# A change to a kernel

A Trainium2 kernel in raw Bass. Each change is traced through the code before it is run; then its result is given, and at the end why.

## The inputs

From the reference program:

~~~python
kernel_name = 'mk_cond_resid_d4_seqx_r2_8e0f27'
~~~

The reference program's inputs, by name, type and shape:

~~~text
x: float32 [4, 1024, 512]
cond_1024: float32 [4, 512]
L0_cond_Wx: float32 [512, 512]
L0_cond_Wh: float32 [512, 512]
L0_cond_b: float32 [512]
L1_cond_conv_b: float32 [512]
L1_cond_Wp: float32 [512, 128]
L1_cond_bp: float32 [128]
L1_cond_Ws: float32 [512, 64]
L1_cond_bs: float32 [64]
L1_cond_A_log: float32 [64]
L1_cond_dt_log: float32 [64]
L1_cond_Wo: float32 [64, 512]
L1_cond_bo: float32 [512]
L2_cond_Wx: float32 [512, 2048]
L2_cond_Wh: float32 [512, 2048]
L2_cond_b: float32 [2048]
L3_cond_base_layer: float32 [512, 512]
L3_cond_w1: float32 [512, 512]
L3_cond_b1: float32 [512]
L3_cond_w2: float32 [512, 8192]
L3_cond_b2: float32 [8192]
L3_cond_ln_g: float32 [512]
L3_cond_ln_b: float32 [512]
~~~

## The kernel

This version passes the check below. Parts that the changes do not touch are left out, as marked.

~~~python
import numpy as np
import concourse.bass as bass
from concourse import mybir
from contextlib import ExitStack
F32 = mybir.dt.float32
F16 = mybir.dt.float16
U32 = mybir.dt.uint32
ALU = mybir.AluOpType
ACT = mybir.ActivationFunctionType
AX = mybir.AxisListType
RMAX = bass.bass_isa.ReduceOp.max
P = 128
NB, T, D = 4, 1024, 512
CT = 32
NCH = T // CT
TOK = NB * CT
KB = D // P
QC = 32
NQ = P // QC
G = 4
GB = G * KB
NS = 64
TAPS = 4
RANK = 8
LN_EPS = 1e-5
H_SCALE = 4096.0
R_SCALE = 8192.0
NH = 2
HB = KB // NH
HG = G * HB
HW = HG * QC
RW = KB * QC
LO = 16
XS = 2 * LO
PIECES = [(a, a + 4) for a in range(0, CT, 4)]
W2C = 2048
W2G = 2 * D * RANK // W2C
W2N = W2G * KB
WQ = W2C // NQ
DP = WQ // RANK
W2BUFS = 3
VROWS = 56
XT_STEP = 4
HALO_STEP = 14
OUT_STEPS = [5, 11, 28, 29]
OUT_FREE_STEP = 8
SSM_MMS = [("u", TAPS - 1, b) for b in range(KB)] + [(c, k, b) for c in "BC" for k in range(TAPS) for b in range(KB)]
SSM_CUTS = [0, 9, 18, 27, 36]
EXP_STEP = 2
SERIES_STEP = 3
CT_STEP = 5
L0_STEPS = [6, 7, 8, 10]
X1_STEP = 6
WO_STEP = 9
X2_STEP = 10
HOLD_STEPS = [30, 31]
HS = CT * NB // 2
HT = HS // 2
LOG1P = (1.9999999998028126, 0.66666679307440023, 0.39998690902876916, 0.28620722106320493, 0.21393250697162652, 0.24413067815745709)
ARRIVE_STEP = 20
L2_STEP = 12
W1_STEP = 1
GELU_STEP = 2
W2_STEPS = [5 + -(-5 * q // 4) for q in range(W2N)]
LMAX_STEP = 5
LMAX_W = 1024
LMAX_N = KB * G * D // LMAX_W
LSCALE_STEP = LMAX_STEP + LMAX_N
LSPLIT_STEP = LSCALE_STEP + 3
H0_STEPS = [LSPLIT_STEP + G * (k + 1) for k in range(KB)]
WPK_STEP = 3
CB_STEP = 9
SSM_PREP_STEP = CT - 1
LAYER_STEP = CT
FIRST_HOLD = 6
def chunk_work(i):
    return dict(rnn=0 <= i < NCH, l0=i >= 0 and i + 1 < NCH, l0_after=i >= 0 and i + 2 < NCH, mid=1 <= i <= NCH,
                lstm=2 <= i <= NCH + 1, out=3 <= i <= NCH + 2)
FIRST_FULL, LAST_FULL = 4, NCH - 3
assert (LAST_FULL + 1 - FIRST_FULL) % 2 == 0
HEAD = list(range(0, FIRST_FULL))
TAIL = list(range(LAST_FULL + 1, NCH + 3))
def resid_stack_kernel(nc, x, cond, l0_Wx, l0_Wh, l0_b, conv_b, Wp, bp, Ws, bs, A_log, dt_log, Wo, bo,
                       l2_Wx, l2_Wh, l2_b, base, w1, b1, w2, b2, ln_g, ln_b, out):
    ctx = ExitStack()
    with ctx:
        def sb(name, shape, dt=F32):
            return ctx.enter_context(nc.sbuf_tensor(name, shape, dt))
        def pb(name):
            return ctx.enter_context(nc.psum_tensor(name, [P, 512], F32))
        def sem(name):
            return ctx.enter_context(nc.semaphore(name))
        stage = sb("stage", [P, 3 * 2048])
        def reuse(at):
            return stage[:, at * KB * TOK:(at + 1) * KB * TOK]
        whl = sb("lstm_Wh_parts", [P, KB, NH, 2, NQ, HW], F16)
        whr = sb("rnn_Wh_parts", [P, KB, 2, NQ, RW], F16)
        wxl = sb("lstm_Wx", [P, KB, G * D])
        wxr = sb("rnn_Wx", [P, KB, D])
        wp = sb("ssm_Wp", [P, KB, 2 * NS])
        ws = sb("ssm_Ws", [P, KB, NS])
        layer = sb("layer_plus_2I", [P, NB, KB, D])
# ... lines 103 to 115 left out
        xscale_r = sb("rnn_in_scale", [P, 1])
        b_lsc = sb("b_lstm_scaled", [P, NH, G, HB])
        spt = sb("softplus_A_dt", [P, 2])
        decay = sb("decay", [P, CT])
        decay1 = sb("decay1", [P, 1])
# ... lines 121 to 129 left out
        def hidden(v):
            return v.rearrange("p (b t n) -> p b t n", b=KB, t=CT)
        HALO = TAPS - 1
# ... lines 133 to 137 left out
        x2 = sb("x2", [P, KB, CT, NB])
        x2s = [sb("x2_scaled_0", [P, KB, CT, NB])[:, :, :, :], hidden(reuse(2))]
        xl = [sb(f"lstm_in_{e}", [P, CT, GB, NB]) for e in range(2)]
        hl = sb("lstm_h_scaled", [P, KB, CT, NB])
        x3s = [sb("x3_scaled_0", [P, KB, CT, NB])[:, :, :, :], hidden(reuse(5))]
        orow = sb("out_rows", [P, D])
        hrs = sb("rnn_h_parts", [P, KB, LO + NB], F16)
        hls = sb("lstm_h_parts", [P, KB, LO + NB], F16)
        tr_r = [sb(f"rnn_sums_{e}", [P, KB, XS + NB]) for e in range(2)]
        tr = [[sb(f"lstm_sums_{h}{e}", [P, HG, XS + NB]) for e in range(2)] for h in range(NH)]
        gate = [sb(f"lstm_gates_2c{h}", [P, G + 1, HB * NB]) for h in range(NH)]
        cell = [t[:, G, :] for t in gate]
        prod = [sb(f"lstm_ig_fc{h}", [P, 2, HB * NB]) for h in range(NH)]
        o_s = [sb(f"lstm_o_scaled{h}", [P, HB * NB]) for h in range(NH)]
        tc = [sb(f"lstm_tanh_c{h}", [P, HB * NB]) for h in range(NH)]
        zabs, zmax, ez, den, rden, sr, qr, bt, ct, drive, pol_a, pol_b, st_ = [
            stage[:, 3 * 512 + HS * q:3 * 512 + HS * (q + 1)] for q in range(13)]
        wpk = stage[:, 6 * 512:10 * 512].rearrange("p (k b c) -> p k b c", k=TAPS, b=KB)
        wo2 = stage[:, 10 * 512:11 * 512]
        y = stage[:, 11 * 512:11 * 512 + TOK].rearrange("p (t n) -> p t n", n=NB)
        states = st_.rearrange("p (t n) -> p t n", n=2)
        st0 = sb("state0", [P, 2])
        spw = sb("softplus_work", [P, 9, 2])
        whl32 = wxl
        xl_flat = [t[:, :, :, :].rearrange("p t g n -> p (t g n)") for t in xl]
        w1s = xl_flat[1].rearrange("p (k n) -> p k n", k=KB)
        w2s = [layer[:, q, :, :].rearrange("p k d -> p (k d)") for q in range(W2BUFS)]
        whr32 = layer[:, W2BUFS - 1, :, :]
        xw = xl_flat[0].rearrange("p (e r a d) -> p e r a d", e=2, r=RANK, d=DP)
        xab = sb("x_a", [RANK, NB, D])
        xbb = xl_flat[1][0:RANK, :].rearrange("p (n d) -> p n d", n=NB)
        baseI = layer[:, NB - 1, :, :]
        crow, lnc, lnq = [t[0:NB, :, :, :].rearrange("p b t n -> p (b t n)") for t in (x2, x2s[0], x3s[0])]
        stat = sb("ln_stat", [NB, 8])
        aeT = sb("aeT", [P, KB, QC])
        hmT = sb("hmT", [P, KB, QC])
        hm_arg = sb("hm_arg", [P, KB, QC])
        psL0, psL1, psR, psOut, psX, psS, psA, psB = [pb(n) for n in
            ("ps_lstm0", "ps_lstm1", "ps_rnn", "ps_out", "ps_x", "ps_ssm", "ps_lstm_in_a", "ps_lstm_in_b")]
        psL = (psL0, psL1)
        arg_r = psR[:, RW:RW + KB * NB].rearrange("p (g n) -> p g n", n=NB)
        arg = [psL0[:, HW + h * HG * NB:HW + (h + 1) * HG * NB].rearrange("p (g n) -> p g n", n=NB) for h in range(NH)]
        psI = (psA, psB)
        d_rnnw, d_rnnx, d_x0, d_rows, d_crow, d_lstmw, d_w1, d_wx, d_ssm, d_xab, d_base, d_b2 = [sem(n) for n in
            ("d_rnnw", "d_rnnx", "d_x0", "d_rows", "d_crow", "d_lstmw", "d_w1", "d_wx", "d_ssm", "d_xab", "d_base", "d_b2")]
        d_w2 = [sem(f"d_w2_{q}") for q in range(W2BUFS)]
        q_id, q_vec, q_cleared = [sem(n) for n in ("q_id", "vec_chain", "cleared")]
        (rows_mm, x0_mm, x0_t, xr0_mm, rmax, rmax_all, r_scaled, r_hi, r_split, rnn_h0_mm, ln_var, ln_std, ln_rows, ln_mm, ln_t,
         w1_mm, hm_t, hm_ready, w2_mm, xw_ready, lmax_s, lmax_all, l_scaled, l_src, l_hi, l_split, lstm_h0_mm, ab_exp,
# ... lines 187 to 192 left out
        x_arrived = sem("x_arrived")
        go = {e: sem(f"go_{e}") for e in ("pe", "act", "vec", "pool")}
        names = [f"{n}{h}" for h in range(NH) for n in ("lstm_mm", "lstm_summed", "lstm_gated", "lstm_cell", "lstm_tanhc",
                                                        "lstm_h_ready", "lstm_in_ready")]
        names += ["rnn_mm", "rnn_x_filled", "rnn_summed", "rnn_tanh", "rnn_h_hi", "rnn_h_ready", "vec_done", "pool_done", "act_done",
                  "xT_mm", "xT_ready", "l0_mm", "l0_ready", "b_mm", "c_mm", "exp_ready", "ct_ready", "y_ready", "wo_mm",
                  "x2_ready", "l2_mm", "l2_ready", "out_mm", "out_ready", "out_stored", "x1_ready", "x3_ready", "next_x_arrived"]
        sets = [{n: sem(f"{n}_{e}") for n in names} for e in range(2)]
# ... lines 201 to 206 left out
        def rows(w):
            return w.rearrange("(k p) n -> p k n", p=P)
        def pipeline(eng, body):
            for i in HEAD:
                body(i, i % 2, i, chunk_work(i), chunk_work(i - 1))
            with nc.Fori(FIRST_FULL, LAST_FULL, 2, engines=[eng.engine], hint_back_edge=True, head_slot={eng.engine: 0}) as i:
                for h in range(2):
                    body(i + h, (FIRST_FULL + h) % 2, None, chunk_work(FIRST_FULL + h), chunk_work(FIRST_FULL + 1))
            for i in TAIL:
                body(i, i % 2, i, chunk_work(i), chunk_work(i - 1))
        def next_chunk(eng, name):
            eng.wait_ge(go[name], 1)
            eng.sem_clear(go[name])
        @block.sync
        def _(sp):
            x_v = x.rearrange("n (i t) d -> i n t d", t=CT)
            out_v = out.rearrange("n (i t) d -> i n t d", t=CT)
            def load_w2(q):
                g, k = q // KB, q % KB
                sp.dma_start(w2s[q % W2BUFS], w2[P * k:P * (k + 1), W2C * g:W2C * (g + 1)]).then_inc(d_w2[q % W2BUFS], 16)
            sp.dma_start(xrow[:, :], x_v[0]).then_inc(d_x0, 16)
            sp.dma_start(whr32, rows(l0_Wh)).then_inc(d_rnnw, 16)
            sp.dma_start(wxr[:, :, :], rows(l0_Wx)).then_inc(d_rnnx, 16)
            sp.wait_ge(d_rows, 16 * 12)
            sp.dma_start(w1s, rows(w1)).then_inc(d_w1, 16)
            sp.dma_start(wp[:, :, :], rows(Wp)).then_inc(d_ssm, 16)
            sp.dma_start(ws[:, :, :], rows(Ws)).then_inc(d_ssm, 16)
            for h in range(2):
                sp.dma_start(wo2[NS * h:NS * (h + 1), :], Wo[:, :]).then_inc(d_ssm, 16)
            sp.dma_start(whl32[:, :, :], rows(l2_Wh)).then_inc(d_lstmw, 16)
            for q in range(W2BUFS - 1):
                load_w2(q)
            def body(i, par, known, w, p):
                S, S_last = sets[par], sets[1 - par]
                if known == 1:
                    sp.wait_ge(l_split, NH * KB * G)
                    sp.wait_ge(lstm_h0_mm, KB)
                    sp.dma_start(wxl[:, :, :], rows(l2_Wx)).then_inc(d_wx, 16)
                if w["l0_after"]:
                    sp.wait_ge(S["xT_mm"], 1)
                    sp.dma_start(xrow[:, :], x_v[i + 2]).then_inc(S["next_x_arrived"], 16)
                if known == 0:
                    sp.wait_ge(r_split, KB)
                    sp.wait_ge(rnn_h0_mm, 1)
                    for q in range(W2BUFS - 1, W2N):
                        if q >= W2BUFS:
                            sp.wait_ge(w2_mm, q - W2BUFS + 1)
                        load_w2(q)
                    sp.dma_start(baseI, rows(base)).then_inc(d_base, 16)
                    sp.wait_ge(w1_mm, 1)
                    for e, dst in ((0, xab[:, :, :]), (1, xbb)):
                        sp.wait_ge(xw_ready, W2G // 2 * (e + 1))
                        for q in range(NQ):
                            for n in range(NB):
                                sp.dma_start(dst[:, n, :].rearrange("r (a q d) -> r a q d", q=NQ, d=DP)[:, :, q, :],
                                             xw[QC * q + n:QC * q + n + 1, e, :, :, :]).then_inc(d_xab, 16)
                if p["out"]:
                    sp.wait_ge(S_last["out_stored"], 16 * NB)
                sp.wait_ge(arrive, 4)
                sp.sem_clear(set_range[1 - par])
                sp.sem_clear(arrive)
                for e in go.values():
                    sp.sem_inc(e, 1)
                if w["out"]:
                    sp.wait_ge(S["out_ready"], 1)
                    for n in range(NB):
                        sp.dma_start(out_v[i - 3, n], orow[CT * n:CT * (n + 1), :]).then_inc(S["out_stored"], 16)
            pipeline(sp, body)
            sp.wait_ge(sets[TAIL[-1] % 2]["out_stored"], 16 * NB)
        @block.gpsimd
        def _(pool):
            nc.gpsimd.memset(ident[:, :], 0.0).then_inc(q_id, 1)
            pool.wait_ge(q_id, 1)
            nc.gpsimd.affine_select(out=ident[:, :], in_=ident[:, :], compare_op=ALU.not_equal, fill=1.0, base=0,
                                    pattern=[[-1, P]], channel_multiplier=1).then_inc(q_id, 1)
            pool.wait_ge(q_id, 2)
            nc.gpsimd.memset(y, 0.0).then_inc(q_id, 1)
            pool.wait_ge(q_id, 3)
            pool.wait_ge(rmax, 1)
            nc.gpsimd.partition_all_reduce(wmaxa[:, 0:1], wmax[:, 0:1], P, RMAX).then_inc(rmax_all, 1)
            def body(_i, par, known, w, p):
                S, S_last = sets[par], sets[1 - par]
                n = [0]
                def step(ins):
                    n[0] += 1
                    ins.then_inc(S["pool_done"], 1)
                    pool.wait_ge(S["pool_done"], n[0])
                Q = nc.gpsimd
                def fill(s):
                    for h in range(NH):
                        if s >= 2:
                            pool.wait_ge(S[f"lstm_summed{h}"], s - 1)
                        elif p["lstm"]:
                            pool.wait_ge(S_last[f"lstm_summed{h}"], CT - 1 + s)
                        Q.tensor_copy(tr[h][s % 2][:, :, XS:XS + NB],
                                      xl[par][:, s, h * HG:(h + 1) * HG, :]).then_inc(S[f"lstm_in_ready{h}"], 1)
                def fill_rnn(s):
                    if s >= 2:
                        pool.wait_ge(S["rnn_summed"], s - 1)
                    else:
                        if p["rnn"]:
                            pool.wait_ge(S_last["rnn_summed"], CT - 1 + s)
                        if s == 0 and p["l0"]:
                            pool.wait_ge(S_last["l0_ready"], KB)
                        if s == 0 and known == 0:
                            pool.wait_ge(x0_t, 1 + KB)
                    Q.tensor_copy(tr_r[s % 2][:, :, XS:XS + NB], xr[par][:, :, s, :]).then_inc(S["rnn_x_filled"], 1)
                def x1_piece(a, z, par=par, S=S):
                    pool.wait_ge(S["rnn_tanh"], z)
                    Q.tensor_tensor(x1T[par][:, :, HALO + a:HALO + z, :], xT[par][:, :, a:z, :], hr[:, :, a:z, :], ALU.add
                                    ).then_inc(S["x1_ready"], 1)
                def x3_piece(a, z, par=par, S=S):
                    for h in range(NH):
                        pool.wait_ge(S[f"lstm_h_ready{h}"], z)
                    Q.tensor_tensor(x3s[par][:, :, a:z, :], x2s[par][:, :, a:z, :], hl[:, :, a:z, :], ALU.add
                                    ).then_inc(S["x3_ready"], 1)
                if w["lstm"]:
                    pool.wait_ge(S_last["l2_ready"], GB)
                if w["rnn"]:
                    fill_rnn(0)
# ... lines 327 to 334 left out
                for s in range(CT):
# ... lines 336 to 341 left out
                    if w["rnn"] and w["mid"] and s == HALO_STEP:
                        pool.wait_ge(S_last["x1_ready"], len(PIECES))
                        step(Q.tensor_copy(x1T[par][:, :, 0:HALO, :], x1T[1 - par][:, :, CT:CT + HALO, :]))
                    for a, z in PIECES:
                        if w["rnn"] and s == z:
                            if w["lstm"]:
                                pool.wait_ge(S["lstm_mm0"], s + 1)
                            x1_piece(a, z)
                        if w["lstm"] and s == z + 1:
                            pool.wait_ge(S["lstm_mm0"], s + 1)
                            x3_piece(a, z)
                next_chunk(pool, "pool")
            pipeline(pool, body)
        @block.scalar
        def _(act):
# ... lines 357 to 365 left out
            act.dma_start(vrow[52:56, :], row(ln_b, P)).then_inc(d_rows, 16)
            act.dma_start(nrow[0:2, :], row(bp, NS)).then_inc(d_rows, 16)
            act.dma_start(nrow[2:3, :], row(bs, NS)).then_inc(d_rows, 16)
            act.dma_start(nrow[3:4, :], row(A_log, NS)).then_inc(d_rows, 16)
            act.dma_start(nrow[4:5, :], row(dt_log, NS)).then_inc(d_rows, 16)
            act.dma_start(b2r[:, :], row(b2, WQ)).then_inc(d_b2, 16)
            act.wait_ge(ln_var, 1)
            nc.scalar.activation(stat[:, 3:4], stat[:, 2:3], ACT.Sqrt).then_inc(ln_std, 1)
            act.wait_ge(x0_mm, 1)
            nc.scalar.activation(xT[0].rearrange("p b t n -> p b n t"),
                                 psX[:, :].rearrange("p (b n t) -> p b n t", b=KB, n=NB), ACT.Identity).then_inc(x0_t, 1)
            act.dma_start(xrow[:, :], x.rearrange("n (i t) d -> i n t d", t=CT)[1]).then_inc(x_arrived, 16)
            nc.scalar.activation(stat[:, 6:7], stat[:, 2:3], ACT.Tanh).then_inc(ln_std, 1)
# ... lines 379 to 391 left out
            A = nc.scalar
            def body(_i, par, known, w, p):
                S, S_last = sets[par], sets[1 - par]
                def hidden_layer():
                    act.wait_ge(hm_t, 1)
                    for m in range(KB):
                        A.activation(hmT[:, m, 0:NB], hm_arg[:, m, 0:NB], ACT.Gelu, bias=b1T[:, m:m + 1]).then_inc(hm_ready, 1)
                def low_rank_rows(g):
                    act.wait_ge(w2_mm, KB * (g + 1))
                    A.activation(xw[:, g // (W2G // 2), :, g % (W2G // 2), :],
                                 (psB, psOut)[g % 2][:, 0:WQ].rearrange("p (d r) -> p r d", r=RANK), ACT.Copy).then_inc(xw_ready, 1)
                def lstm_weights(u):
                    k, g = u // G, u % G
                    src = whl32[:, k, g * D:(g + 1) * D]
                    if u == 0:
                        act.wait_ge(l_scaled, 1)
                    A.activation(src, src, ACT.Identity, scale=lgate[:, g // (G - 1):g // (G - 1) + 1]).then_inc(l_src, 1)
                    act.wait_ge(l_src, u + 1)
                    for h in range(NH):
                        A.activation(whl[:, k, h, 0, :, g * HB * QC:(g + 1) * HB * QC].rearrange("p j (b c) -> p j b c", b=HB),
                                     src.rearrange("p (h b j c) -> p h j b c", h=NH, b=HB, j=NQ)[:, h], ACT.Copy).then_inc(l_hi, 1)
                def gates(h, s):
                    act.wait_ge(S[f"lstm_summed{h}"], s + 1)
                    A.activation(gate[h][:, 0:G, :].rearrange("p g q -> p (g q)"), psL0[:, HW + h * HG * NB:HW + (h + 1) * HG * NB],
                                 ACT.Tanh, scale=gate_scale).then_inc(S[f"lstm_gated{h}"], 1)
                def out_gate(h, s):
                    act.wait_ge(S[f"lstm_gated{h}"], s + 1)
                    A.activation(o_s[h][:, :], gate[h][:, 2, :], ACT.Copy, scale=H_SCALE, bias=H_SCALE)
                def tanh_cell(h, s):
                    act.wait_ge(S[f"lstm_cell{h}"], s + 1)
                    A.activation(tc[h][:, :], cell[h], ACT.Tanh, scale=0.5).then_inc(S[f"lstm_tanhc{h}"], 1)
                for s in range(CT):
# ... lines 424 to 437 left out
                    if known == 0:
# ... lines 439 to 444 left out
                        if WPK_STEP <= s < WPK_STEP + TAPS * KB // 2:
                            if s == WPK_STEP:
                                act.wait_ge(d_ssm, 16 * 4)
                            for u in range(2 * (s - WPK_STEP), 2 * (s - WPK_STEP + 1)):
                                k, b = u // KB, u % KB
# ... lines 450 to 467 left out
                    if w["mid"]:
                        if s == EXP_STEP:
                            act.wait_ge(S["b_mm"], 1)
                            A.activation(zabs, psS[:, 0:HS], ACT.Abs, bias=b_BC[:, 0:1]).then_inc(S["act_done"], 1)
                            act.wait_ge(S["act_done"], 1)
                            A.activation(ez, zabs, ACT.Exp, scale=-1.0).then_inc(S["exp_ready"], 1)
                        if s == EXP_STEP + 1:
                            A.activation(zmax, psS[:, 0:HS], ACT.Relu, bias=b_BC[:, 0:1]).then_inc(S["exp_ready"], 1)
                        if s == CT_STEP:
                            act.wait_ge(S["c_mm"], 1)
                            A.activation(ct, psB[:, 0:HS], ACT.Tanh, bias=b_BC[:, 1:2]).then_inc(S["ct_ready"], 1)
                        if X2_STEP <= s < X2_STEP + 2:
                            act.wait_ge(S["wo_mm"], 1)
# ... lines 481 to 505 left out
        def _(vec):
            n = [0]
            def prep(ins, wait=True):
                n[0] += 1
                ins.then_inc(q_vec, 1)
                if wait:
                    vec.wait_ge(q_vec, n[0])
            V = nc.vector
            CLEAR = [hrs[:, :, :], hls[:, :, :], cell[0], cell[1], st0[:, :], x1T[0][:, :, :, :], psL0[:, :], psL1[:, :], psR[:, :],
# ... lines 515 to 528 left out
            def scales(e, hs):
                prep(V.tensor_scalar(wpow[:, e:e + 1], wmaxa[:, e:e + 1], 1e-18, None, ALU.max))
                prep(V.tensor_scalar(wpow[:, e:e + 1].bitcast(U32), wpow[:, e:e + 1].bitcast(U32), 0x7F800000, None, ALU.bitwise_and))
                prep(V.tensor_scalar(wscale[:, e:e + 1].bitcast(U32), wpow[:, e:e + 1].bitcast(U32), 0x7F800000, None, ALU.bitwise_xor))
                prep(V.tensor_scalar(wscale[:, e:e + 1], wscale[:, e:e + 1], 4096.0, None, ALU.mult), wait=False)
                prep(V.tensor_scalar(unscale[:, e:e + 1], wpow[:, e:e + 1], 0.5 / 4096.0 / hs, None, ALU.mult))
            vec.wait_ge(rows_mm, 3)
            prep(V.tensor_copy(vecT[:, :], psS[:, 0:VROWS]), wait=False)
            prep(V.tensor_copy(nvec[:, :], psS[:, VROWS:VROWS + 5]))
            vec.wait_ge(rmax_all, 1)
# ... lines 539 to 542 left out
            V.tensor_scalar(b_rsc[:, :], b_rnn, xscale_r[:, :], None, ALU.mult).then_inc(r_scaled, 1)
            prep(V.tensor_scalar(cond_l[:, :, 0:NB], condT, 2 * H_SCALE, None, ALU.mult), wait=False)
            vec.wait_ge(ln_std, 1)
            prep(V.reciprocal(stat[:, 5:6], stat[:, 3:4]))
# ... lines 547 to 559 left out
            def prepare(r):
# ... lines 561 to 578 left out
                if r == LSCALE_STEP + 2:
                    prep(V.tensor_scalar(lgate[:, 0:1], wscale[:, 1:2], 0.25, None, ALU.mult), wait=False)
                    V.tensor_scalar(lgate[:, 1:2], wscale[:, 1:2], 0.5, None, ALU.mult).then_inc(l_scaled, 1)
                    vec.wait_ge(l_scaled, 1)
                    prep(V.tensor_scalar(xscale[:, 1:2], wscale[:, 1:2], H_SCALE, None, ALU.mult), wait=False)
                    prep(V.tensor_scalar(xscale[:, 0:1], wscale[:, 1:2], 0.5 * H_SCALE, None, ALU.mult))
                    for g in range(G):
                        prep(V.tensor_scalar(b_lsc[:, :, g, :], b_lstm[:, g * KB:(g + 1) * KB].rearrange("p (h b) -> p h b", h=NH),
                                             xscale[:, g // (G - 1):g // (G - 1) + 1], None, ALU.mult), wait=(g == G - 1))
                if LSPLIT_STEP < r <= LSPLIT_STEP + KB * G:
# ... lines 589 to 591 left out
                    hi0, lo0, hi1, lo1 = [whl[:, k, h, e, :, g * HB * QC:(g + 1) * HB * QC].rearrange("p j (b c) -> p j b c", b=HB)
                                          for h in range(NH) for e in range(2)]
                    vec.wait_ge(l_hi, NH * u + 1)
                    V.tensor_tensor(lo0, s4[:, 0], hi0, ALU.subtract).then_inc(l_split, 1)
                    vec.wait_ge(l_hi, NH * u + 2)
                    V.tensor_tensor(lo1, s4[:, 1], hi1, ALU.subtract).then_inc(l_split, 1)
                if r == CB_STEP + 1:
                    vec.wait_ge(cb_mm, 1)
                    V.tensor_tensor(b_BC[:, :], nvec[:, 0:2], psL0[:, 0:2], ALU.add).then_inc(cb_ready, 1)
                if SSM_PREP_STEP <= r < SSM_PREP_STEP + 4:
                    a_exp, a_max, a_den, a_s, a_q, a_0, a_1 = [spw[:, q, :] for q in range(1, 8)]
                    if r == SSM_PREP_STEP:
                        vec.wait_ge(ab_exp, 2)
                        prep(V.tensor_scalar(a_max, ab, 0.0, None, ALU.max), wait=False)
                        prep(V.tensor_scalar(a_den, a_exp, 2.0, None, ALU.add))
                        prep(V.reciprocal(a_den, a_den))
# ... lines 608 to 617 left out
                    if r == SSM_PREP_STEP + 3:
                        prep(V.tensor_tensor(spt[:, :], a_1, a_max, ALU.add))
                        prep(V.tensor_tensor(decay1[:, :], spt[:, 0:1], spt[:, 1:2], ALU.mult))
                        prep(V.tensor_scalar(decay1[:, :], decay1[:, :], -1.0, 1.0, ALU.mult, ALU.add))
                        prep(V.memset(decay[:, :], 1.0))
                        V.tensor_scalar(decay[:, :], decay[:, :], decay1[:, :], None, ALU.mult).then_inc(ssm_consts, 1)
                if r == LAYER_STEP:
                    vec.wait_ge(d_base, 16)
                    vec.wait_ge(q_id, 2)
                    for b in range(KB):
                        d = baseI[:, b, P * b:P * (b + 1)]
                        prep(V.scalar_tensor_tensor(out=d, in0=ident[:, :], scalar=2.0, in1=d, op0=ALU.mult, op1=ALU.add), wait=(b == KB - 1))
                if r > LAYER_STEP and (r - LAYER_STEP) % 2 == 1:
                    u = (r - LAYER_STEP) // 2
                    vec.wait_ge(layer_mm, u + 1)
                    V.tensor_tensor(layer[:, u // KB, u % KB, :], psOut[:, :], baseI[:, u % KB, :], ALU.add
                                    ).then_inc(layer_ready, 1)
            def body(_i, par, known, w, p):
                S, S_last = sets[par], sets[1 - par]
                n = [0]
                def mark(ins):
                    n[0] += 1
                    ins.then_inc(S["vec_done"], 1)
                    return n[0]
                def half(t, h):
                    return t[:, h * HB:(h + 1) * HB]
                def transpose(h, s):
                    if known == 2 and s == 0:
                        vec.wait_ge(lstm_h0_mm, KB)
                    if s == 0:
                        vec.wait_ge(S[f"lstm_in_ready{h}"], 1)
                    vec.wait_ge(S[f"lstm_mm{h}"], s + 1)
                    return mark(V.transpose(tr[h][s % 2][:, :, 0:QC], psL[h][:, 0:HW].rearrange("p (g c) -> p g c", c=QC)))
                def reduce(h, s, at):
                    vec.wait_ge(S["vec_done"], at)
                    three = tr[h][s % 2][:, :, :].rearrange("p g (s n) -> p g s n", n=NB)[:, :, 0:XS // NB + 1:LO // NB, :]
                    V.tensor_reduce(arg[h], three.rearrange("p g s n -> p g n s"), AX.X, ALU.add
                                    ).then_inc(S[f"lstm_summed{h}"], 1)
                def products(h, s):
                    vec.wait_ge(S[f"lstm_gated{h}"], s + 1)
                    return mark(V.scalar_tensor_tensor(out=prod[h][:, :, :], in0=gate[h][:, 0:2, :], scalar=1.0,
                                                       in1=gate[h][:, G - 1:G + 1, :], op0=ALU.add, op1=ALU.mult))
                def new_cell(h, at):
                    vec.wait_ge(S["vec_done"], at)
                    V.scalar_tensor_tensor(out=cell[h], in0=prod[h][:, 1, :], scalar=0.5, in1=prod[h][:, 0, :],
                                           op0=ALU.mult, op1=ALU.add).then_inc(S[f"lstm_cell{h}"], 1)
                def next_x_filled(h, s):
                    if s + 1 < CT:
                        vec.wait_ge(S[f"lstm_in_ready{h}"], s + 2)
                def tanh_done(h, s):
                    vec.wait_ge(S[f"lstm_tanhc{h}"], s + 1)
                o3 = [t[:, :].rearrange("p (b n) -> p b n", b=HB) for t in o_s]
                t3 = [t[:, :].rearrange("p (b n) -> p b n", b=HB) for t in tc]
                def h_part(h, s):
                    return mark(V.tensor_tensor(half(hl, h)[:, :, s, :], o3[h], t3[h], ALU.mult))
                def hi_part(h):
                    return mark(V.tensor_tensor(half(hls, h)[:, :, 0:NB], o3[h], t3[h], ALU.mult))
                def lo_part(h, s, at):
                    vec.wait_ge(S["vec_done"], at)
                    V.tensor_tensor(half(hls, h)[:, :, LO:LO + NB], half(hl, h)[:, :, s, :], half(hls, h)[:, :, 0:NB], ALU.subtract
                                    ).then_inc(S[f"lstm_h_ready{h}"], 1)
                def ssm_stage(s, part):
# ... lines 680 to 685 left out
                    if s == SERIES_STEP + 1 and part == 0:
                        m_den[0] = mark(V.reciprocal(rden[:, HT:HS], den[:, HT:HS]))
                    if s == SERIES_STEP + 1 and part == 2:
                        vec.wait_ge(S["vec_done"], m_den[0])
# ... lines 690 to 700 left out
                    if s == SERIES_STEP + 3 and part == 2:
                        series(pol_a, pol_b, LOG1P[1], qr)
                        series(pol_b, pol_a, LOG1P[0], sr)
                    if s == SERIES_STEP + 4 and part == 0:
                        vec.wait_ge(S["exp_ready"], 2)
                        vec.wait_ge(S["vec_done"], m_p[0])
                        m_p[0] = mark(V.tensor_tensor(bt, pol_b, zmax, ALU.add))
                    if s == SERIES_STEP + 4 and part == 2:
                        vec.wait_ge(S["vec_done"], m_p[0])
                        at = mark(V.scalar_tensor_tensor(out=drive, in0=psS[:, HS:2 * HS], scalar=b_u, in1=bt, op0=ALU.add, op1=ALU.mult))
                        vec.wait_ge(S["vec_done"], at)
                        scan(0)
                    if s == SERIES_STEP + 5 and part == 0:
                        m_p[0] = scan(1)
                    if s == SERIES_STEP + 5 and part == 2:
                        vec.wait_ge(S["vec_done"], m_p[0])
                        vec.wait_ge(S["ct_ready"], 1)
                        mark(V.tensor_copy(st0[:, :], states[:, CT - 1, :]))
                        if known == 1:
                            vec.wait_ge(q_id, 3)
                        for h in range(2):
                            own = slice(NS * h, NS * (h + 1))
                            V.scalar_tensor_tensor(out=y[own, :, 2 * h:2 * h + 2], in0=states[own], scalar=spt[own, 1:2],
                                                   in1=ct.rearrange("p (t n) -> p t n", n=2)[own], op0=ALU.mult, op1=ALU.mult
                                                   ).then_inc(S["y_ready"], 1)
                def series(out_, in_, c, x_):
                    vec.wait_ge(S["vec_done"], m_p[0])
                    m_p[0] = mark(V.scalar_tensor_tensor(out=out_, in0=in_, scalar=c, in1=x_, op0=ALU.add, op1=ALU.mult))
                def scan(j):
                    dv = drive.rearrange("p (t n) -> p t n", n=2)
                    return mark(V.tensor_tensor_scan(states[:, :, j], decay[:, :], dv[:, :, j], st0[:, j:j + 1], ALU.mult, ALU.add))
                m_den, m_q, m_p = [0], [0], [0]
                def transpose_rnn(s):
                    if known == 0 and s == 0:
                        vec.wait_ge(rnn_h0_mm, 1)
                    vec.wait_ge(S["rnn_x_filled"], s + 1)
                    vec.wait_ge(S["rnn_mm"], s + 1)
                    return mark(V.transpose(tr_r[s % 2][:, :, 0:QC], psR[:, 0:RW].rearrange("p (g c) -> p g c", c=QC)))
                def reduce_rnn(s, at):
                    vec.wait_ge(S["vec_done"], at)
                    three = tr_r[s % 2][:, :, :].rearrange("p g (s n) -> p g s n", n=NB)[:, :, 0:XS // NB + 1:LO // NB, :]
                    V.tensor_reduce(arg_r, three.rearrange("p g s n -> p g n s"), AX.X, ALU.add).then_inc(S["rnn_summed"], 1)
                def rnn_hi(S_, s):
                    vec.wait_ge(S_["rnn_tanh"], s + 1)
                    V.tensor_scalar(hrs[:, :, 0:NB], hr[:, :, s, :], R_SCALE, None, ALU.mult).then_inc(S_["rnn_h_hi"], 1)
                def rnn_lo(S_, s):
                    vec.wait_ge(S_["rnn_h_hi"], s + 1)
                    V.scalar_tensor_tensor(out=hrs[:, :, LO:LO + NB], in0=hr[:, :, s, :], scalar=R_SCALE, in1=hrs[:, :, 0:NB],
                                           op0=ALU.mult, op1=ALU.subtract).then_inc(S_["rnn_h_ready"], 1)
                carried = w["rnn"] and p["lstm"]
                if carried:
                    rnn_hi(S_last, CT - 1)
                for s in range(CT):
                    if s == ARRIVE_STEP:
                        vec.sem_inc(arrive, 1)
                    if w["mid"] and not w["lstm"]:
                        ssm_stage(s, 0)
                    if w["lstm"]:
                        at = transpose(0, s)
                        if s == 0 and carried:
                            rnn_lo(S_last, CT - 1)
                        reduce(0, s, at)
                        at = transpose(1, s)
                        p_at = products(0, s)
                        reduce(1, s, at)
                        new_cell(0, p_at)
                        if w["rnn"]:
                            r_at = transpose_rnn(s)
                        p_at = products(1, s)
# ... lines 770 to 787 left out
                    if w["mid"]:
                        ssm_stage(s, 2)
                    if w["rnn"] and (s + 1 < CT or not w["lstm"]):
                        rnn_hi(S, s)
                        rnn_lo(S, s)
                    if known in (0, 1):
                        prepare(CT * known + s)
                next_chunk(vec, "vec")
            pipeline(vec, body)
        @block.tensor
        def _(pe):
            mm = nc.tensor.matmul
            def hold(n, bank=psS):
                for _ in range(n):
                    mm(bank[:, 3 * TOK:4 * TOK], ident[:, :], ident[:, :], start=True, stop=True)
            pe.wait_ge(q_id, 2)
            hold(FIRST_HOLD, psOut)
            pe.wait_ge(d_x0, 16)
# ... lines 806 to 808 left out
            pe.wait_ge(d_rows, 16 * 12)
            mm(psS[:, 0:VROWS], vrow[:, :], ident[0:VROWS, 0:VROWS], start=True, stop=True).then_inc(rows_mm, 1)
            for h in range(2):
                mm(psS[NS * h:NS * (h + 1), VROWS:VROWS + 5], nrow[:, :], ident[0:5, 0:5], start=True, stop=True,
                   tile_position=(0, NS * h)).then_inc(rows_mm, 1)
            hold(FIRST_HOLD, psOut)
            pe.wait_ge(x0_t, 1)
# ... lines 816 to 825 left out
            def light(r):
                s = r % CT
                if r < CT:
                    return (r > 0 and s not in (XT_STEP, CB_STEP) and r not in W2_STEPS and r not in H0_STEPS
                            and s not in L0_STEPS)
                return s == X2_STEP + 1
            def prepare(r):
# ... lines 833 to 859 left out
                if r == CB_STEP:
                    pe.wait_ge(d_ssm, 16 * 4)
                    for c in range(2):
                        for b in range(KB):
# ... lines 864 to 867 left out
                if r == LSCALE_STEP:
                    pe.wait_ge(lmax_s, 1)
                    mm(psL1[0:1, 0:P], wmax[:, 1:2], ident[:, :], start=True, stop=True).then_inc(lmax_row, 1)
                if r == LSCALE_STEP + 1:
                    pe.wait_ge(lmax_top, 1)
                    mm(psL1[:, P:P + 1], ident[0:1, 0:1].to_broadcast([1, P]), wmaxa[0:1, 1:2], start=True, stop=True).then_inc(lmax_all, 1)
                if r in H0_STEPS:
                    k = H0_STEPS.index(r)
# ... lines 876 to 885 left out
                if r >= LAYER_STEP and (r - LAYER_STEP) % 2 == 0:
# ... lines 887 to 892 left out
                    w_ = xab[:, u // KB, P * (u % KB):P * (u % KB + 1)]
                    mm(psOut[:, :], w_, xbb[:, u // KB, :], start=True, stop=True).then_inc(layer_mm, 1)
            def body(_i, par, known, w, p):
                S, S_last = sets[par], sets[1 - par]
                for s in range(CT):
# ... lines 898 to 903 left out
                        def products(h, k, parts=(0, 1)):
                            for e in parts:
                                for j in range(NQ):
                                    ins = mm(psL[h][QC * j:QC * j + LO + NB, 0:HW], hls[:, k, :], whl[:, k, h, e, j, :],
                                             start=(k == 0 and e == 0), stop=(k == KB - 1 and e == 1), tile_position=(0, QC * j))
                            return ins
# ... lines 910 to 970 left out
                    if w["mid"] and s < len(SSM_CUTS) - 1:
                        if s == 0:
                            pe.wait_ge(S_last["x1_ready"], len(PIECES))
                            if known == 1:
                                pe.wait_ge(wpk_ready, TAPS * KB)
                            if p["mid"]:
                                pe.wait_ge(S_last["l2_ready"], GB)
                        for q in range(SSM_CUTS[s], SSM_CUTS[s + 1]):
                            c, k, b = SSM_MMS[q]
                            w_ = dict(u=ws[:, b, :], B=wpk[:, k, b, 0:NS], C=wpk[:, k, b, NS:2 * NS])[c]
                            first, end = (b == 0, b == KB - 1) if c == "u" else (k == 0 and b == 0, k == TAPS - 1 and b == KB - 1)
                            for h in range(2):
                                o_ = dict(u=psS[NS * h:NS * (h + 1), HS:2 * HS], B=psS[NS * h:NS * (h + 1), 0:HS],
                                          C=psB[NS * h:NS * (h + 1), 0:HS])[c]
                                last = mm(o_.rearrange("p (t n) -> p t n", n=2), w_, x1T[1 - par][:, b, k:k + CT, 2 * h:2 * h + 2],
                                          start=first, stop=end, tile_position=(0, NS * h))
                            if end and c == "B":
                                last.then_inc(S["b_mm"], 1)
                            if end and c == "C":
                                last.then_inc(S["c_mm"], 1)
                    if w["l0"] and s in L0_STEPS:
# ... lines 992 to 994 left out
                        if m == 1 and w["mid"]:
                            pe.wait_ge(S["ct_ready"], 1)
                        if m >= 2:
                            pe.wait_ge(S["l0_ready"], m - 1)
                        for k in range(KB):
                            last = rnn_in(mm, wxr, xT[1 - par], (psA, psX if known == 0 else psB)[m % 2], m, k)
                        last.then_inc(S["l0_mm"], 1)
                    if w["mid"] and X1_STEP <= s < X1_STEP + KB:
                        b = s - X1_STEP
                        if b == 0 and w["l0"]:
                            pe.wait_ge(S["xT_ready"], 1)
                        mm(psX[:, TOK * b:TOK * (b + 1)], ident[:, :], x1T[1 - par][:, b, HALO:HALO + CT, :].rearrange("p t n -> p (t n)"),
                           start=(b == 0), stop=False)
                    if s in HOLD_STEPS and known != 1:
                        hold(3)
                    elif known in (0, 1) and light(CT * known + s):
                        hold(3)
                    if w["mid"] and s == WO_STEP:
                        pe.wait_ge(S["y_ready"], 2)
                        for b in range(KB):
                            last = mm(psX[:, TOK * b:TOK * (b + 1)], wo2[:, P * b:P * (b + 1)], y.rearrange("p t n -> p (t n)"),
                                      start=False, stop=(b == KB - 1))
                        last.then_inc(S["wo_mm"], 1)
                    if w["mid"] and L2_STEP <= s < L2_STEP + GB:
                        u = s - L2_STEP
                        g, b = u // KB, u % KB
                        if u == 0:
                            if known == 1:
                                pe.wait_ge(d_wx, 16)
                            pe.wait_ge(S["x2_ready"], KB)
                            if w["l0"]:
                                pe.wait_ge(S["l0_ready"], KB)
                        if u >= 2:
                            pe.wait_ge(S["l2_ready"], u - 1)
                        for k in range(KB):
                            w_ = wxl[:, k, g * D + P * b:g * D + P * (b + 1)]
                            last = mm(psI[b % 2][:, TOK * b:TOK * (b + 1)], w_, x2[:, k, :, :].rearrange("p t n -> p (t n)"),
                                      start=(k == 0), stop=(k == KB - 1))
                        last.then_inc(S["l2_mm"], 1)
                next_chunk(pe, "pe")
            pipeline(pe, body)
def x_transpose(mm, xrow, psX, ident, b):
    w_ = xrow[:, P * b:P * (b + 1)]
    return mm(psX[:, TOK * b:TOK * (b + 1)], w_, ident[:, :], start=True, stop=True)
def rnn_in(mm, wxr, xT, psI, m, k):
    w_ = wxr[:, k, P * m:P * (m + 1)]
    return mm(psI[:, TOK * m:TOK * (m + 1)], w_, xT[:, k, :, :].rearrange("p t n -> p (t n)"),
              start=(k == 0), stop=(k == KB - 1))
N_CLEAR = 13
_INS = ['x', 'cond_1024', 'L0_cond_Wx', 'L0_cond_Wh', 'L0_cond_b', 'L1_cond_conv_b', 'L1_cond_Wp', 'L1_cond_bp',
# ... lines 1045 to 1047 left out
def kernel(**inputs):
    import concourse.bacc as bacc
    from concourse.bass_utils import run_bass_kernel_spmd
    nc = bacc.Bacc("TRN2", target_bir_lowering=False, num_devices=1)
    arrays, args = {}, []
    for name in _INS:
        a = np.ascontiguousarray(inputs[name])
        arrays[f"in_{name}"] = a
        args.append(nc.dram_tensor(f"in_{name}", a.shape, mybir.dt.from_np(a.dtype), kind="ExternalInput").ap())
    out = nc.dram_tensor("out_0", (NB, T, D), F32, kind="ExternalOutput").ap()
# ... lines 1058 to 1061 left out
~~~

## The check

Each version is built for the chip and then run in the instruction-level simulator with its race detector on. The run must end, and the outputs must be finite and agree with the reference within bounds. A version can fail by a data race, a semaphore race, a deadlock, NaN or inf, wrong values, a read of memory that it has not written, or a refusal by the build. The simulator fills memory that was never written with NaN and refuses most reads of bytes that still belong to an earlier tile.

## Change 1, to the kernel above

~~~diff
--- before.py
+++ after.py
@@ -42,18 +42,18 @@
 VROWS = 56
 XT_STEP = 4
 HALO_STEP = 14
-OUT_STEPS = [5, 11, 28, 29]
+OUT_STEPS = [11, 28, 29, 30]
 OUT_FREE_STEP = 8
 SSM_MMS = [("u", TAPS - 1, b) for b in range(KB)] + [(c, k, b) for c in "BC" for k in range(TAPS) for b in range(KB)]
-SSM_CUTS = [0, 9, 18, 27, 36]
+SSM_CUTS = [0, 8, 16, 24, 32, 32, 36]
 EXP_STEP = 2
 SERIES_STEP = 3
-CT_STEP = 5
+CT_STEP = 6
 L0_STEPS = [6, 7, 8, 10]
 X1_STEP = 6
 WO_STEP = 9
 X2_STEP = 10
-HOLD_STEPS = [30, 31]
+HOLD_STEPS = [31]
 HS = CT * NB // 2
 HT = HS // 2
 LOG1P = (1.9999999998028126, 0.66666679307440023, 0.39998690902876916, 0.28620722106320493, 0.21393250697162652, 0.24413067815745709)
@@ -153,9 +153,9 @@
         zabs, zmax, ez, den, rden, sr, qr, bt, ct, drive, pol_a, pol_b, st_ = [
             stage[:, 3 * 512 + HS * q:3 * 512 + HS * (q + 1)] for q in range(13)]
         wpk = stage[:, 6 * 512:10 * 512].rearrange("p (k b c) -> p k b c", k=TAPS, b=KB)
-        wo2 = stage[:, 10 * 512:11 * 512]
-        y = stage[:, 11 * 512:11 * 512 + TOK].rearrange("p (t n) -> p t n", n=NB)
+        y = stage[:, 11 * 512:11 * 512 + HS]
         states = st_.rearrange("p (t n) -> p t n", n=2)
+        wo_pad = sb("ssm_Wo_by_half", [P, 2, D])
         st0 = sb("state0", [P, 2])
         spw = sb("softplus_work", [P, 9, 2])
         whl32 = wxl
@@ -231,8 +231,9 @@
             sp.dma_start(w1s, rows(w1)).then_inc(d_w1, 16)
             sp.dma_start(wp[:, :, :], rows(Wp)).then_inc(d_ssm, 16)
             sp.dma_start(ws[:, :, :], rows(Ws)).then_inc(d_ssm, 16)
+            sp.wait_ge(q_id, 3)
             for h in range(2):
-                sp.dma_start(wo2[NS * h:NS * (h + 1), :], Wo[:, :]).then_inc(d_ssm, 16)
+                sp.dma_start(wo_pad[NS * h:NS * (h + 1), h, :], Wo[:, :]).then_inc(d_ssm, 16)
             sp.dma_start(whl32[:, :, :], rows(l2_Wh)).then_inc(d_lstmw, 16)
             for q in range(W2BUFS - 1):
                 load_w2(q)
@@ -280,7 +281,7 @@
             nc.gpsimd.affine_select(out=ident[:, :], in_=ident[:, :], compare_op=ALU.not_equal, fill=1.0, base=0,
                                     pattern=[[-1, P]], channel_multiplier=1).then_inc(q_id, 1)
             pool.wait_ge(q_id, 2)
-            nc.gpsimd.memset(y, 0.0).then_inc(q_id, 1)
+            nc.gpsimd.memset(wo_pad[:, :, :], 0.0).then_inc(q_id, 1)
             pool.wait_ge(q_id, 3)
             pool.wait_ge(rmax, 1)
             nc.gpsimd.partition_all_reduce(wmaxa[:, 0:1], wmax[:, 0:1], P, RMAX).then_inc(rmax_all, 1)
@@ -644,8 +645,6 @@
                 def transpose(h, s):
                     if known == 2 and s == 0:
                         vec.wait_ge(lstm_h0_mm, KB)
-                    if s == 0:
-                        vec.wait_ge(S[f"lstm_in_ready{h}"], 1)
                     vec.wait_ge(S[f"lstm_mm{h}"], s + 1)
                     return mark(V.transpose(tr[h][s % 2][:, :, 0:QC], psL[h][:, 0:HW].rearrange("p (g c) -> p g c", c=QC)))
                 def reduce(h, s, at):
@@ -716,13 +715,8 @@
                         vec.wait_ge(S["vec_done"], m_p[0])
                         vec.wait_ge(S["ct_ready"], 1)
                         mark(V.tensor_copy(st0[:, :], states[:, CT - 1, :]))
-                        if known == 1:
-                            vec.wait_ge(q_id, 3)
-                        for h in range(2):
-                            own = slice(NS * h, NS * (h + 1))
-                            V.scalar_tensor_tensor(out=y[own, :, 2 * h:2 * h + 2], in0=states[own], scalar=spt[own, 1:2],
-                                                   in1=ct.rearrange("p (t n) -> p t n", n=2)[own], op0=ALU.mult, op1=ALU.mult
-                                                   ).then_inc(S["y_ready"], 1)
+                        V.scalar_tensor_tensor(out=y, in0=st_, scalar=spt[:, 1:2], in1=ct, op0=ALU.mult, op1=ALU.mult
+                                               ).then_inc(S["y_ready"], 1)
                 def series(out_, in_, c, x_):
                     vec.wait_ge(S["vec_done"], m_p[0])
                     m_p[0] = mark(V.scalar_tensor_tensor(out=out_, in0=in_, scalar=c, in1=x_, op0=ALU.add, op1=ALU.mult))
@@ -748,6 +742,9 @@
                     V.scalar_tensor_tensor(out=hrs[:, :, LO:LO + NB], in0=hr[:, :, s, :], scalar=R_SCALE, in1=hrs[:, :, 0:NB],
                                            op0=ALU.mult, op1=ALU.subtract).then_inc(S_["rnn_h_ready"], 1)
                 carried = w["rnn"] and p["lstm"]
+                if w["lstm"]:
+                    for h in range(NH):
+                        vec.wait_ge(S[f"lstm_in_ready{h}"], 1)
                 if carried:
                     rnn_hi(S_last, CT - 1)
                 for s in range(CT):
@@ -1010,10 +1007,12 @@
                     elif known in (0, 1) and light(CT * known + s):
                         hold(3)
                     if w["mid"] and s == WO_STEP:
-                        pe.wait_ge(S["y_ready"], 2)
+                        pe.wait_ge(S["y_ready"], 1)
                         for b in range(KB):
-                            last = mm(psX[:, TOK * b:TOK * (b + 1)], wo2[:, P * b:P * (b + 1)], y.rearrange("p t n -> p (t n)"),
-                                      start=False, stop=(b == KB - 1))
+                            o_ = psX[:, TOK * b:TOK * (b + 1)].rearrange("p (t n) -> p t n", n=NB)
+                            for h in range(2):
+                                last = mm(o_[:, :, 2 * h:2 * h + 2], wo_pad[:, h, P * b:P * (b + 1)],
+                                          y.rearrange("p (t n) -> p t n", n=2), start=False, stop=(b == KB - 1 and h == 1))
                         last.then_inc(S["wo_mm"], 1)
                     if w["mid"] and L2_STEP <= s < L2_STEP + GB:
                         u = s - L2_STEP
~~~

### Trace

1. The diff, hunk by hunk.
 - `OUT_STEPS` becomes 11, 28, 29, 30. `SSM_CUTS` gets six intervals. `CT_STEP` goes from 5 to 6. `HOLD_STEPS` keeps 31. Banks touched: psOut, psS, psB.
 - `wo2` goes, and `y` shrinks to `[P, HS]` in `stage`. `wo_pad` `[P, 2, D]` is new.
 - sync waits for `q_id` 3, then loads Wo twice into `wo_pad`.
 - gpsimd zeroes `wo_pad` instead of `y`.
 - The `lstm_in_ready{h}` waits move from `transpose` to the start of the vector body.
 - One vector operation writes all of `y`; `y_ready` is incremented once.
 - PE waits for `y_ready` 1 and issues two matmuls per block into strided psX columns.

2. `SSM_CUTS`. `SSM_MMS` holds 4 u, 16 B and 16 C entries. Steps 0 to 5 take 0-7, 8-15, 16-23, 24-31, none, and 32-35. Every entry is issued once. The last B is index 19, in step 2, where it also was before (18-26), so `b_mm` still meets ACT at `EXP_STEP` 2. In the empty step 4 `last` is not read inside the loop. The last C, index 35, is issued in step 5.

3. Does the later C close a cycle with ACT? ACT at s=6 waits `c_mm` 1, which PE's step 5 gives. The recurrent work PE prints ahead of it needs hidden values of step 4, hence ACT gates of step 4, which ACT has issued before its s=6. PE then waits `ct_ready` at m == 1, s=7, given by ACT's s=6. The vector engine waits `ct_ready` in s=8. Each wait points to an earlier step, so no cycle shows.

4. psB as a bank. C writes it in steps 2 to 5, and PE's s=0 wait for `S_last["l2_ready"]` of GB covers the earlier L2 readers. ACT reads psB after `c_mm`. PE's next psB writer is L0 m=1 at s=7, behind `ct_ready`; m=0 at s=6 uses psA. The bank has no unordered pair. In chunk 0 psX replaces psB and `mid` is false. Low-rank rows finish early: `W2_STEPS` ends at 5+19=24 of chunk 0.

5. psS. B and u finish by step 2. The vector engine reads u columns 64:128 at s=7, and PE's holds write columns 384:512 of the same bank, where different columns would still collide. In the steady loop the only hold is now s=31, after PE waited `y_ready` at s=9, which follows the u read on the in-order vector queue. Chunk 1's light hold is at s=11, also after it. Chunk 0's step 30 still holds through `light(30)`, since H0 steps are 20, 24, 28 and 32.

6. `OUT_STEPS`. There are still four entries. Is x3s overwritten before PE's step 30 reads it? In the next body the pool writes that buffer first at s=5, after `lstm_mm0` reaches 6; PE issues that after the previous step 30, and the Trainium skill's TensorE page says matmuls start and complete in program order. Moving the first use from 5 to 11 stays ahead of the arrival step 20 used on the vector side. The PE output matmuls, the psOut evacuation and the use of `OUT_FREE_STEP` are left out; nothing is concluded from them.

7. `wo_pad`. gpsimd increments `q_id` at ident memset, affine_select and the `wo_pad` memset, each awaited, with no outside dependency before the third. Sync's `q_id` 3 is therefore reachable, and the only increment that can make it 3 is the memset's. The two DMAs then write rows 0:64 of slot 0 and rows 64:128 of slot 1; the other halves stay zero. `d_ssm` still totals 4 transfers: wp, ws and two Wo. PE waits `d_ssm` 64 at `CB_STEP` in chunk 0, before the first read in chunk 1. Zeros and weights are both ordered before it.

8. Space. `wo_pad` costs 2*512*4 = 4096 bytes per partition, while the freed `wo2` lies inside `stage` and returns nothing. Large printed tensors: stage 24576, whl 32768, whr 8192, wxl 32768, wxr 8192, layer 32768, xl 16384, xab 8192, with smaller ones about 185600 bytes. Hidden allocations (ident, xT, xr, x1T, hr, xrow and others) are not printed in full, so the total cannot be formed. The limit by the Trainium skill's SBUF page is about 208 KiB, 212992 bytes; this remains a modest risk.

9. `y`. It spans stage 5632:5696; wpk ends at 5120 and the work tiles at 1536+13*64=2368. The printed views overlap nothing. `st_`, `ct` and `y` are all 128 by 64, t-major with two batches. The operation replaces two half-partition ones with the same `spt` scalar, and all operands start at partition 0. `st_` comes from scans 0 and 1: the `vec_done` wait covers scan(1), whose count includes the earlier scan(0). Every partition is written, so the removed memset and its `q_id` wait are not needed, and zero weights meet finite values.

10. The write-after-read on `y`. PE's previous matmuls feed `wo_mm`, then x2, then PE's own wait on `x2_ready` at s=12, before its next chunk. The vector write at s=8 of the next body needs `ct_ready`, which comes from PE's later C matmuls. The order holds.

11. The Wo product. For b=0, h=0 the output is psX columns t*4+0..1, 32 by 2; the moving `y` is 32 by 2; weights are 128 by 128. With h=1 it is columns t*4+2..3. Half h of the partitions holds batches 2h and 2h+1, and the zero half removes the other. b=3 is the same with columns 384:512. The identity matmuls ran first, with start only at b=0, so all written bits are set and `start=False` adds. The strided columns set and use only addressed bits. `y_ready` reaches exactly 1 and the wait asks for 1. The last matmul is b=3, h=1, and carries `wo_mm`.

12. The moved waits. Does waiting before `rnn_hi(S_last, CT - 1)` block the pool? `fill(0)` waits only previous-body values: `lstm_summed` 31 and, before it, among others `l2_ready` and `fill_rnn(0)`'s `rnn_summed` 31 and `l0_ready`. None needs this body's `rnn_hi`. Lines 327 to 334 are left out, so the place of `fill(0)` is not seen. Both `lstm_in_ready` waits still precede the first reduce, and later fills stay guarded by `next_x_filled`.

13. Weighing. No printed line yields a fault. The riskiest new access is PE's read of `wo_pad` halves with full-partition `y`, closed by `sp.wait_ge(q_id, 3)`, the `d_ssm` wait and `y_ready`. The residual risks are the unseen output path at step 30 and the 4 KiB of space. The forecast is a pass.

Verdict before the run: it passes the check (chance of passing: 77 in 100).

### Result

The version passed the check. It also gave the right result on a Trainium2 chip.

## Why change 1 passed

A near version failed with a data race:

~~~text
PsumBankConflict: PSUM bank conflict (core 0): PE WRITE(ps_x) and the earlier PE WRITE(ps_x) both use PSUM bank 4, partitions 0-31, and nothing orders them: the earlier instruction is PE instruction #1667 and engine PE is only synchronized with PE instructions through #1627. PSUM collision: two Tensor Engine matmuls from different row tiles (stationary operands at SBUF partitions 0 and 64, tiling mode 64x128) write the same PSUM bank quadrant (partitions 0-127 and 0-127) without ordering. The PE array runs different row tiles of one tiling mode concurrently; on trn2 this is NRT error 1004 (PSUM_COLLISION) at 4 or more fp32 columns per matmul and silently wrong sums at 1-2 columns.
[cut]
~~~

From that version to this one:

~~~diff
--- before.py
+++ after.py
@@ -154,7 +154,7 @@
             stage[:, 3 * 512 + HS * q:3 * 512 + HS * (q + 1)] for q in range(13)]
         wpk = stage[:, 6 * 512:10 * 512].rearrange("p (k b c) -> p k b c", k=TAPS, b=KB)
-        wo2 = stage[:, 10 * 512:11 * 512]
         y = stage[:, 11 * 512:11 * 512 + HS]
         states = st_.rearrange("p (t n) -> p t n", n=2)
+        wo_pad = sb("ssm_Wo_by_half", [P, 2, D])
         st0 = sb("state0", [P, 2])
         spw = sb("softplus_work", [P, 9, 2])
@@ -232,6 +232,7 @@
             sp.dma_start(wp[:, :, :], rows(Wp)).then_inc(d_ssm, 16)
             sp.dma_start(ws[:, :, :], rows(Ws)).then_inc(d_ssm, 16)
+            sp.wait_ge(q_id, 3)
             for h in range(2):
-                sp.dma_start(wo2[NS * h:NS * (h + 1), :], Wo[:, :]).then_inc(d_ssm, 16)
+                sp.dma_start(wo_pad[NS * h:NS * (h + 1), h, :], Wo[:, :]).then_inc(d_ssm, 16)
             sp.dma_start(whl32[:, :, :], rows(l2_Wh)).then_inc(d_lstmw, 16)
             for q in range(W2BUFS - 1):
@@ -281,4 +282,6 @@
                                     pattern=[[-1, P]], channel_multiplier=1).then_inc(q_id, 1)
             pool.wait_ge(q_id, 2)
+            nc.gpsimd.memset(wo_pad[:, :, :], 0.0).then_inc(q_id, 1)
+            pool.wait_ge(q_id, 3)
             pool.wait_ge(rmax, 1)
             nc.gpsimd.partition_all_reduce(wmaxa[:, 0:1], wmax[:, 0:1], P, RMAX).then_inc(rmax_all, 1)
@@ -1009,8 +1012,6 @@
                             o_ = psX[:, TOK * b:TOK * (b + 1)].rearrange("p (t n) -> p t n", n=NB)
                             for h in range(2):
-                                own = slice(NS * h, NS * (h + 1))
-                                last = mm(o_[:, :, 2 * h:2 * h + 2], wo2[own, P * b:P * (b + 1)],
-                                          y[own].rearrange("p (t n) -> p t n", n=2),
-                                          start=False, stop=(b == KB - 1), tile_position=(NS * h, 0))
+                                last = mm(o_[:, :, 2 * h:2 * h + 2], wo_pad[:, h, P * b:P * (b + 1)],
+                                          y.rearrange("p (t n) -> p t n", n=2), start=False, stop=(b == KB - 1 and h == 1))
                         last.then_inc(S["wo_mm"], 1)
                     if w["mid"] and L2_STEP <= s < L2_STEP + GB:
~~~

The place that could most easily have broken is the Wo product, where two matmuls per block write psX. The version keeps both on full-height operands: `wo_pad[:, h, P * b:P * (b + 1)]` and the whole of `y` have 128 partitions, so no two matmuls there come from different row tiles. The unwanted half is removed by zeros: `nc.gpsimd.memset(wo_pad[:, :, :], 0.0)` increments `q_id`, sync waits `q_id` 3, and only then do the two DMAs fill rows 0 to 63 of slot 0 and rows 64 to 127 of slot 1. PE waits `d_ssm` 64 before use.

The near version sliced `wo2[own, ...]` and `y[own]` with `tile_position=(NS * h, 0)`. Its message names row tiles at SBUF partitions 0 and 64, mode 64x128, writing ps_x, bank 4, unordered. That the pair is two consecutive `h` matmuls is likely; the message gives only #1667 for the earlier one. Disjoint columns did not help.

The rule, stated by the message and by the Trainium skill's PSUM page: different row tiles of one tiling mode may not write one bank quadrant at the same time, and software must order them. At 64 columns per matmul the message's 1004 case applies; no run of the near version on a chip is shown.

The trace in hindsight. Step 11 decided it: it found weights "128 by 128", the zero half and start only at b=0, so values and accumulation are right. It did not ask whether the two writes into psX come from different row tiles, the hazard the near version met; full-height operands close that without the step saying so. Step 13 named PE's read of the `wo_pad` halves as riskiest and closed it by waits, which are needed for values; it did not name the bank.

The result settles the two open doubts: the 4096 added bytes fit, and the output path through step 30 holds. Steps 6, 8 and 12 leaned on left-out lines and said so.

To carry over. When a matmul is split over partition halves that write one PSUM bank, check whether the halves are row tiles at different start partitions. Disjoint columns do not order them; zero-padded full-height weights avoid the split.
